# Attention phase: score and max PSUM buffers regrouped into rings of three single banks, with score and exp semaphores counted per head

A Trainium2 kernel in raw Bass, reviewed for correctness before it was run.

## The reference

~~~python
import numpy as np
import jax
import jax.numpy as jnp
def _softmax(x, axis=-1):
    return jax.nn.softmax(x, axis=axis)
def _gelu(x):
    return jax.nn.gelu(x, approximate=True)
def _silu(x):
    return jax.nn.silu(x)
def _sigmoid(x):
    return jax.nn.sigmoid(x)
def _layernorm(x, axis=-1, eps=1e-05):
    m = jnp.mean(x, axis=axis, keepdims=True)
    v = jnp.var(x, axis=axis, keepdims=True)
    return (x - m) / jnp.sqrt(v + eps)
def _scatter_add(tgt, idx, src, axis=0):
    return tgt.at[idx].add(src)
def _segment_sum(src, seg, n):
    return jax.ops.segment_sum(src, seg, n)
kernel_name = 'mk_seq_preln_d1_jaxref_r4_bbcf32'
def setup_inputs(seed: int=0):
    np.random.seed(seed)
    _w = jnp.asarray
    def _L0_attn_setup():
        import jax, jax.numpy as jnp
        import numpy as np
        B, S, D_IN = (2, 512, 512)
        D_OUT, DL, H = (512, 128, 16)
        DH = D_OUT // H
        key = jax.random.key(seed)
        ks = jax.random.split(key, 20)
        g = lambda k, shp: jax.random.normal(k, shp, dtype=jnp.float32) * 0.02
        return {'x': jax.random.normal(ks[0], (B, S, D_IN), dtype=jnp.float32), 'wq_w': g(ks[1], (D_IN, D_OUT)), 'wq_b': g(ks[2], (D_OUT,)), 'wk_w': g(ks[3], (D_IN, D_OUT)), 'wk_b': g(ks[4], (D_OUT,)), 'wkl_w': g(ks[5], (D_OUT, DL)), 'wkl_b': g(ks[6], (DL,)), 'wv_w': g(ks[7], (D_IN, D_OUT)), 'wv_b': g(ks[8], (D_OUT,)), 'wvl_w': g(ks[9], (D_OUT, DL)), 'wvl_b': g(ks[10], (DL,)), 'upk_w': g(ks[11], (H, DL, DH)), 'upk_b': g(ks[12], (H, DH)), 'upv_w': g(ks[13], (H, DL, DH)), 'upv_b': g(ks[14], (H, DH)), 'wo_w': g(ks[15], (D_OUT, D_OUT)), 'wo_b': g(ks[16], (D_OUT,))}
    _L0_attn_in = _L0_attn_setup()
    def _L0_ffn_setup():
        import jax, jax.numpy as jnp
        import numpy as np
        NUM_EXPERTS = 8
        TOP_K = 2
        ROUTED_SCALE = 1.0
        D_MODEL = 512
        D_FFN = 352
        key = jax.random.key(seed)
        ks = jax.random.split(key, 8)
        s = 0.02
        return {'hidden_states': jax.random.normal(ks[0], (2, 256, D_MODEL), jnp.float32), 'gate_w': jax.random.normal(ks[1], (NUM_EXPERTS, D_MODEL), jnp.float32) * s, 'w_gate': jax.random.normal(ks[2], (NUM_EXPERTS, D_MODEL, D_FFN), jnp.float32) * s, 'w_up': jax.random.normal(ks[3], (NUM_EXPERTS, D_MODEL, D_FFN), jnp.float32) * s, 'w_down': jax.random.normal(ks[4], (NUM_EXPERTS, D_FFN, D_MODEL), jnp.float32) * s, 'sw_gate': jax.random.normal(ks[5], (D_MODEL, D_FFN), jnp.float32) * s, 'sw_up': jax.random.normal(ks[6], (D_MODEL, D_FFN), jnp.float32) * s, 'sw_down': jax.random.normal(ks[7], (D_FFN, D_MODEL), jnp.float32) * s}
    _L0_ffn_in = _L0_ffn_setup()
    _d = {'L0_attn_x': _L0_attn_in['x'], 'L0_attn_wq_w': _L0_attn_in['wq_w'], 'L0_attn_wq_b': _L0_attn_in['wq_b'], 'L0_attn_wk_w': _L0_attn_in['wk_w'], 'L0_attn_wk_b': _L0_attn_in['wk_b'], 'L0_attn_wkl_w': _L0_attn_in['wkl_w'], 'L0_attn_wkl_b': _L0_attn_in['wkl_b'], 'L0_attn_wv_w': _L0_attn_in['wv_w'], 'L0_attn_wv_b': _L0_attn_in['wv_b'], 'L0_attn_wvl_w': _L0_attn_in['wvl_w'], 'L0_attn_wvl_b': _L0_attn_in['wvl_b'], 'L0_attn_upk_w': _L0_attn_in['upk_w'], 'L0_attn_upk_b': _L0_attn_in['upk_b'], 'L0_attn_upv_w': _L0_attn_in['upv_w'], 'L0_attn_upv_b': _L0_attn_in['upv_b'], 'L0_attn_wo_w': _L0_attn_in['wo_w'], 'L0_attn_wo_b': _L0_attn_in['wo_b'], 'L0_ffn_gate_w': _L0_ffn_in['gate_w'], 'L0_ffn_w_gate': _L0_ffn_in['w_gate'], 'L0_ffn_w_up': _L0_ffn_in['w_up'], 'L0_ffn_w_down': _L0_ffn_in['w_down'], 'L0_ffn_sw_gate': _L0_ffn_in['sw_gate'], 'L0_ffn_sw_up': _L0_ffn_in['sw_up'], 'L0_ffn_sw_down': _L0_ffn_in['sw_down']}
    _x0 = _d['L0_attn_x']
    _d['L0_attn_x'] = jax.random.normal(jax.random.fold_in(jax.random.key(seed), 1), (2, 2048, 512), dtype=_x0.dtype)
    del _x0
    return _d
def reference(L0_attn_x, L0_attn_wq_w, L0_attn_wq_b, L0_attn_wk_w, L0_attn_wk_b, L0_attn_wkl_w, L0_attn_wkl_b, L0_attn_wv_w, L0_attn_wv_b, L0_attn_wvl_w, L0_attn_wvl_b, L0_attn_upk_w, L0_attn_upk_b, L0_attn_upv_w, L0_attn_upv_b, L0_attn_wo_w, L0_attn_wo_b, L0_ffn_gate_w, L0_ffn_w_gate, L0_ffn_w_up, L0_ffn_w_down, L0_ffn_sw_gate, L0_ffn_sw_up, L0_ffn_sw_down):
    def _L0_attn_ref(x, wq_w, wq_b, wk_w, wk_b, wkl_w, wkl_b, wv_w, wv_b, wvl_w, wvl_b, upk_w, upk_b, upv_w, upv_b, wo_w, wo_b):
        import jax, jax.numpy as jnp
        import numpy as np
        B, S, D_IN = (2, 512, 512)
        D_OUT, DL, H = (512, 128, 16)
        DH = D_OUT // H
        b, s, _ = x.shape
        k_lat = (x @ wk_w + wk_b) @ wkl_w + wkl_b
        v_lat = (x @ wv_w + wv_b) @ wvl_w + wvl_b
        q = (x @ wq_w + wq_b).reshape(b, s, H, DH).transpose(0, 2, 1, 3)
        k = jnp.einsum('bsl,hld->bhsd', k_lat, upk_w) + upk_b[None, :, None, :]
        v = jnp.einsum('bsl,hld->bhsd', v_lat, upv_w) + upv_b[None, :, None, :]
        scores = jnp.einsum('bhqd,bhkd->bhqk', q, k) / jnp.sqrt(jnp.float32(DH))
        causal = jnp.tril(jnp.ones((s, s), dtype=bool))
        scores = jnp.where(causal[None, None], scores, -jnp.inf)
        attn = jax.nn.softmax(scores, axis=-1)
        out = jnp.einsum('bhqk,bhkd->bhqd', attn, v)
        out = out.transpose(0, 2, 1, 3).reshape(b, s, D_OUT)
        return out @ wo_w + wo_b
    def _L0_ffn_ref(hidden_states, gate_w, w_gate, w_up, w_down, sw_gate, sw_up, sw_down):
        import jax, jax.numpy as jnp
        import numpy as np
        NUM_EXPERTS = 8
        TOP_K = 2
        ROUTED_SCALE = 1.0
        D_MODEL = 512
        D_FFN = 352
        B, S, D = hidden_states.shape
        x = hidden_states.reshape(-1, D)
        T = x.shape[0]
        logits = jnp.einsum('td,ed->te', x.astype(jnp.float32), gate_w)
        probs = jax.nn.softmax(logits, axis=-1)
        topk_w, topk_ids = jax.lax.top_k(probs, TOP_K)
        topk_w = topk_w / jnp.sum(topk_w, axis=-1, keepdims=True)
        gates = jnp.zeros((T, NUM_EXPERTS), jnp.float32).at[jnp.arange(T)[:, None], topk_ids].add(topk_w)
        gates = gates.astype(x.dtype)
        g = jnp.einsum('td,edf->etf', x, w_gate)
        u = jnp.einsum('td,edf->etf', x, w_up)
        h = jax.nn.silu(g) * u
        down = jnp.einsum('etf,efd->etd', h, w_down)
        routed = jnp.einsum('te,etd->td', gates, down)
        routed = routed * ROUTED_SCALE
        shared = jax.nn.silu(x @ sw_gate) * (x @ sw_up) @ sw_down
        out = routed + shared
        return out.reshape(B, S, D)
    x = L0_attn_x
    x = x + _L0_attn_ref(_layernorm(x, axis=-1), L0_attn_wq_w, L0_attn_wq_b, L0_attn_wk_w, L0_attn_wk_b, L0_attn_wkl_w, L0_attn_wkl_b, L0_attn_wv_w, L0_attn_wv_b, L0_attn_wvl_w, L0_attn_wvl_b, L0_attn_upk_w, L0_attn_upk_b, L0_attn_upv_w, L0_attn_upv_b, L0_attn_wo_w, L0_attn_wo_b)
    x = x + _L0_ffn_ref(_layernorm(x, axis=-1), L0_ffn_gate_w, L0_ffn_w_gate, L0_ffn_w_up, L0_ffn_w_down, L0_ffn_sw_gate, L0_ffn_sw_up, L0_ffn_sw_down)
    return x
_drawn_inputs = setup_inputs
def setup_inputs(seed=0):
    import zlib
    import numpy as np
    out = dict(_drawn_inputs(seed))
    spreads = {}
    factors = {'L0_attn_wq_w': 8.0,
     'L0_attn_wq_b': 8.0,
     'L0_attn_wk_w': 8.0,
     'L0_attn_wk_b': 200.0,
     'L0_attn_wkl_w': 8.0,
     'L0_attn_wkl_b': 200.0,
     'L0_attn_wv_w': 8.0,
     'L0_attn_wv_b': 8.0,
     'L0_attn_wvl_w': 8.0,
     'L0_attn_wvl_b': 30.317,
     'L0_attn_upk_w': 8.0,
     'L0_attn_upk_b': 200.0,
     'L0_attn_upv_w': 8.0,
     'L0_attn_upv_b': 48.72,
     'L0_attn_wo_w': 5.837,
     'L0_attn_wo_b': 81.669,
     'L0_ffn_gate_w': 8.0,
     'L0_ffn_w_gate': 8.0,
     'L0_ffn_w_up': 8.0,
     'L0_ffn_w_down': 8.0,
     'L0_ffn_sw_gate': 8.0,
     'L0_ffn_sw_up': 8.0,
     'L0_ffn_sw_down': 8.0}
    for name, (base, spread) in spreads.items():
        noise = np.random.default_rng([zlib.crc32(name.encode()), seed]).standard_normal(out[name].shape)
        drawn = base * np.exp(spread * noise) if base else spread * noise
        out[name] = jnp.asarray(drawn.astype(out[name].dtype))
    for name, factor in factors.items():
        out[name] = (out[name] * factor).astype(out[name].dtype)
    return out
~~~

## The kernel before

This version passed the check below.

Parts that the change does not touch are left out, as marked.

~~~python
from contextlib import ExitStack
import concourse.bass as bass
from concourse import mybir
F32 = mybir.dt.float32
F32R = mybir.dt.float32r
I32 = mybir.dt.int32
U32 = mybir.dt.uint32
ALU = mybir.AluOpType
ACT = mybir.ActivationFunctionType
AX = mybir.AxisListType
P = 128
BATCH, SEQ, D = 2, 2048, 512
T = BATCH * SEQ
H, DH, DL = 16, 32, 128
KD = D // P
CH = 512
NCH = T // CH
CPB = SEQ // CH
TPC = CH // P
EPS = 1e-5
E = 8
F = 352
FS = [(0, P), (P, P), (2 * P, F - 2 * P)]
NF = len(FS)
NT = T // P
class Alloc:
    def __init__(self, nc, ctx):
        self.nc, self.ctx = nc, ctx
    def sb(self, name, shape, dt=F32):
        return self.ctx.enter_context(self.nc.sbuf_tensor(name, shape, dt))
    def bank(self, name, cols=512, dt=F32):
        return self.ctx.enter_context(self.nc.psum_tensor(name, [P, cols], dt))
    def sem(self, name):
        return self.ctx.enter_context(self.nc.semaphore(name))
# ... lines 35 to 50 left out
def phase_project(nc, x, w, scratch):
    with ExitStack() as ctx:
# ... lines 53 to 74 left out
        vo = al.sb("a_vo", [P, TPC, D])
        tb = [al.bank(f"a_tb{n}") for n in range(KD)]
        ob = [al.bank(f"a_ob{n}") for n in range(4)]
        s_kv = al.sem("a_wk_wv_in")
        s_w = al.sem("a_weights_in")
# ... lines 80 to 98 left out
        s_out = al.sem("a_bank_read")
        s_st = al.sem("a_stored")
        s_free = al.sem("a_stage_free")
        NP = 2 + KD + KD + TPC
        Q0, K0, V0 = 2, 2 + KD, 2 + 2 * KD
        with nc.Block() as block:
            @block.sync
            def _(sp):
                with nc.allow_non_contiguous_dma(reason="bias columns"):
                    for n, name in ((1, "wk_w"), (2, "wv_w"), (0, "wq_w")):
                        sp.dma_start(wstage[:, n], w[name].rearrange("(k p) n -> p k n", p=P)).then_inc(s_kv if n else s_w, 16)
                    for n, name in enumerate(("wkl_w", "wvl_w")):
                        sp.dma_start(lat[:, n], w[name].rearrange("(k p) n -> p k n", p=P)).then_inc(s_w, 16)
# ... lines 112 to 120 left out
                def store(c):
                    rows = "(k p) t -> p k t"
                    sp.wait_ge(s_out, c * NP + K0)
                    sp.dma_start(scratch["qh"][c].rearrange(rows, p=P), f32(qh[:])).then_inc(s_st, 16)
                    sp.dma_start(scratch["ql"][c].rearrange(rows, p=P), f32(ql[:])).then_inc(s_st, 16)
                    sp.wait_ge(s_out, c * NP + V0)
                    sp.dma_start(scratch["kh"][c].rearrange(rows, p=P), f32(kh[:])).then_inc(s_st, 16)
                    sp.dma_start(scratch["kl"][c].rearrange(rows, p=P), f32(kl[:])).then_inc(s_st, 16)
                    sp.wait_ge(s_out, c * NP + NP)
                    sp.dma_start(scratch["v"][c].rearrange("(t p) n -> p t n", p=P), vo[:]).then_inc(s_st, 16)
                    sp.wait_ge(s_st, c * 80 + 80)
                    sp.nop().then_inc(s_free, 1)
                with sp.Fori(0, NCH) as c:
# ... lines 134 to 150 left out
            def _(act):
# ... lines 152 to 167 left out
                def high(c, js, first=False):
                    for j in js:
                        if j == Q0 and not first:
                            act.wait_ge(s_free, c)
                        act.wait_ge(s_mm, c * NP + j + 1)
                        dst, bias = (
                            (lh[:, j], bcol[:, 4, 2 + j:3 + j]) if j < Q0 else
                            (qh[:, j - Q0], bcol[:, 0, j - Q0:j - Q0 + 1]) if j < K0 else
                            (kh[:, j - K0], bcol[:, 3, j - K0:j - K0 + 1]))
                        act.activation(dst, ob[j % 4][:], ACT.Identity, bias=bias).then_inc(s_hi, 1)
# ... lines 178 to 188 left out
            def _(v):
# ... lines 190 to 208 left out
                def low(c, js):
                    for j in js:
                        if j < V0:
                            v.wait_ge(s_hi, c * V0 + j + 1)
                            dst, hi, bias = (
                                (ll[:, j], lh[:, j], bcol[:, 4, 2 + j:3 + j]) if j < Q0 else
                                (ql[:, j - Q0], qh[:, j - Q0], bcol[:, 0, j - Q0:j - Q0 + 1]) if j < K0 else
                                (kl[:, j - K0], kh[:, j - K0], bcol[:, 3, j - K0:j - K0 + 1]))
                            ins = v.scalar_tensor_tensor(out=dst, in0=ob[j % 4][:], scalar=bias, in1=f32(hi), op0=ALU.add, op1=ALU.subtract)
                        else:
                            v.wait_ge(s_mm, c * NP + j + 1)
                            ins = v.tensor_tensor(vo[:, j - V0], ob[j % 4][:], vb[:], ALU.add)
# ... lines 221 to 240 left out
            def _(pe):
# ... lines 242 to 271 left out
                def products(c, js, first=False):
                    for j in js:
                        if not (first and j < 4):
                            pe.wait_ge(s_out, c * NP + (j - 3 if j >= 4 else -((NP - 1 - j) % 4)))
                        bank = ob[j % 4][:]
                        if j < K0:
                            if j == 0:
                                pe.wait_ge(s_xl, c * KD + KD)
                            for k in range(KD):
                                wh, wl = ((fh[:, j, k], fl[:, j, k]) if j < Q0 else
                                          (wqh[:, k, (j - Q0) * P:(j - Q0 + 1) * P], wql[:, k, (j - Q0) * P:(j - Q0 + 1) * P]))
                                ins = mm3(nc, bank, wh, wl, xh[:, k], xl[:, k], k == 0, k == KD - 1)
                        elif j < V0:
                            m = j - K0
                            ins = mm3(nc, bank, uh[:, 0, m * P:(m + 1) * P], ul[:, 0, m * P:(m + 1) * P], lh[:, 0], ll[:, 0], True, True)
                        else:
                            t = j - V0
                            ins = mm3(nc, bank, lh[:, 1, t * P:(t + 1) * P], ll[:, 1, t * P:(t + 1) * P], uh[:, 1], ul[:, 1], True, True)
                        ins.then_inc(s_mm, 1)
                pe.wait_ge(s_split, 5)
# ... lines 292 to 300 left out
GPB = H // 4
NG = BATCH * GPB
HG = 4
PAIRS = 2
NQ = SEQ // CH
SCALE = 1.0 / DH ** 0.5
POOL_TILES = ((), (0, 1, 2, 4, 5), (0, 1, 2, 4, 5, 7, 8), (0, 1, 2, 4, 5, 7, 8, 10, 11, 12))
FINISH = (2, 4, 4, 2)
KRING = 6
# ... lines 310 to 317 left out
def key_chunk_before(it, j):
    before = NQ * it + j - KRING
    return divmod(before, NQ) if before >= 0 else None
def attention_plan(units, steps, first_step):
    stream, pending, turn_at = [], None, {}
# ... lines 323 to 353 left out
    for u, (it, q) in enumerate(units):
        at = 0
        if it:
            at = first_step[u - NQ + 1] + 5
            kb = key_chunk_before(it, q)
            if kb is not None:
                at = max(at, first_step[NQ * kb[0] + NQ - 1] + 2 * TPC * (kb[1] + 1) + 5)
        released.append(at)
    due = [max(first_step[u] - 6, 0) for u in range(len(units))]
    start = turn_at[0] + 1
    upto, pos = [], start
    for n in range(len(steps)):
        slope = 0.0
        for u in range(len(units)):
            if turn_at[u] >= pos:
                slope = max(slope, (total[turn_at[u] + 1] - total[pos]) / max(rooms[due[u]] - rooms[n], 1400))
        upto_cost = slope * (rooms[n + 1] - rooms[n]) + (total[pos] if n == 0 else carry)
        while pos < len(stream) and total[pos] + costs[pos] / 2 < upto_cost:
            if stream[pos][0] == "max" and released[stream[pos][1]] > n:
                upto_cost = total[pos]
                break
# ... lines 375 to 378 left out
    for n in range(len(steps)):
        for i in range(upto[n - 1] if n else start, upto[n]):
            if stream[i][0] == "turn":
                turn_step[stream[i][1]] = n
# ... lines 383 to 391 left out
        self.rin = al.sb("rin", [P, KD, CH])
def load_attention(dma, scratch, c, ahead):
    return dma(ahead.oin[:], scratch["oT"][bass.ds(c, 1)].rearrange("c (k p) t -> p (c k) t", p=P))
def load_rows(dma, x, c, xin):
    return dma(xin[:], x[bass.ds(c * CH, CH), :].rearrange("(t p) n -> p t n", p=P))
def load_reciprocals(dma, scratch, c, ahead):
    loads = []
    for j in range(H // KD):
        src = scratch["rsum"][bass.ds(c, 1), bass.ds(j, 1), :]
        src = bass.AP(src.tensor, src.offset, [[0, DH], [H // KD * CH, KD], [1, CH]])
        loads.append(dma(ahead.rin[j * DH:(j + 1) * DH], src))
    return loads
def batch_rows(scratch, name, b):
    return scratch[name][b * CPB:(b + 1) * CPB].rearrange("c h t -> (c h) t")
def phase_attention(nc, x, w, scratch, ahead):
    units, steps, first_step = attention_steps()
    stream, start, upto, turn_at, turn_step = attention_plan(units, steps, first_step)
    NS, NU = len(steps), len(units)
    NPB, NST, NMX = 8, 2, 2
    KR = HG * DH - DH
    MROW = KR
    maxes_before = [0]
    for what in stream:
        maxes_before.append(maxes_before[-1] + (what[0] == "max"))
    pool_ops, one_ops = [], []
    for n, (u, q, kt, p) in enumerate(steps):
        if kt in POOL_TILES[q]:
            if kt != POOL_TILES[q][0]:
                pool_ops.append(n)
        elif p:
            one_ops.append(n)
    summed = [u for u, (it, q) in enumerate(units) if POOL_TILES[q]]
    def masked(n):
        u, q, kt, p = steps[n]
        return TPC * PAIRS * u + PAIRS * (kt - TPC * q) + p
    def item_shares(n):
        here, there = upto[n - 1] if n else start, upto[n]
        return [here + (there - here) * k // 3 for k in range(4)]
    def pool_count(n):
# ... lines 431 to 442 left out
    def unit_ending(n, offset):
        for u in range(NU):
            if first_step[u + 1] + (offset[units[u][1]] if isinstance(offset, tuple) else offset) == n:
                return u
        return None
    with ExitStack() as ctx:
        al = Alloc(nc, ctx)
        ident = al.sb("b_ident", [P, P])
        ones = al.sb("b_ones", [P, DH])
        qb = al.sb("b_q", [MROW + 1, HG, SEQ], F32R)
        kb = al.sb("b_k", [MROW + 1, HG, KRING * CH], F32R)
        vbuf = al.sb("b_v", [P, SEQ // P, HG * DH])
        pt = [al.sb(f"b_pt{n}", [P, 2, CH]) for n in range(NPB)]
        acc = [al.sb(f"b_acc{n}", [P, HG, CH]) for n in range(2)]
        mpart = [al.sb(f"b_mpart{n}", [P, TPC, HG, NQ]) for n in range(2)]
        mt = [al.sb(f"b_mt{n}", [P, TPC, MROW + 1]) for n in range(2)]
        rows = [al.sb(f"b_rows{n}", [MROW + 1, CH], F32R) for n in range(2)]
        ost = [al.sb(f"b_ost{n}", [P, CH]) for n in range(2)]
        sst = [al.sb(f"b_sst{n}", [P, CH]) for n in range(2)]
        sooner = al.sb("b_sooner", [P, P])
        later = al.sb("b_later", [P, CH])
        unread = [al.sb(f"b_unread{n}", [P, CH], mybir.dt.bfloat16) for n in range(2)]
        stb = [al.bank(f"b_st{n}", 2 * CH) for n in range(NST)]
        mxb = [al.bank(f"b_mx{n}") for n in range(NMX)]
        ob, sb = al.bank("b_ob"), al.bank("b_sb")
        sums, rsum = al.sb("b_sums", [CPB * H, CH]), al.sb("b_rsum", [CPB * H, CH])
        s_cst = al.sem("b_constants_made")
        s_set = al.sem("b_buffers_set")
        s_ahead = al.sem("b_weights_in")
        s_sum = al.sem("b_sums_in")
        s_rec = al.sem("b_reciprocals_made")
        s_rst = al.sem("b_reciprocals_stored")
        s_first = al.sem("b_chunk_in")
        s_q = [al.sem(f"b_q{j}_in") for j in range(NQ)]
        s_k = [[al.sem(f"b_k{j}_in{n}") for n in range(2)] for j in range(NQ)]
        s_v = [al.sem(f"b_v{j}_in") for j in range(NQ)]
        s_item = al.sem("b_item_made")
        s_red = al.sem("b_partial_max")
        s_mcol = al.sem("b_max_columns")
        s_turn = al.sem("b_max_rows")
        s_row = [al.sem(f"b_row{j}_in") for j in range(NQ)]
        s_st = al.sem("b_scores_made")
        s_msk = al.sem("b_scores_masked")
        s_exp = al.sem("b_exp_made")
        s_pv = al.sem("b_values_used")
        s_one = al.sem("b_ones_used")
# ... lines 489 to 494 left out
        NCST = 7
        NSET = 3
        with nc.Block() as block:
            @block.gpsimd
            def _(g):
# ... lines 500 to 503 left out
                                pattern=[[1, P]], channel_multiplier=-1).then_inc(s_cst, 1)
                g.memset(ones[:], 1.0).then_inc(s_cst, 1)
                g.memset(later[:], 0.0).then_inc(s_cst, 1)
                g.wait_ge(s_cst, 6)
                g.affine_select(out=later[:, CH - P:], in_=later[:, CH - P:], compare_op=ALU.is_ge, fill=-1e30, base=0,
                                pattern=[[-1, P]], channel_multiplier=1).then_inc(s_cst, 1)
                for i, n in enumerate(pool_ops):
                    u, q, kt, p = steps[n]
                    f = summed.index(u)
                    out = acc[f % 2][:, 2 * p:2 * p + 2]
                    lo = max(kt - TPC * q, 0) * P
                    so_far = out
                    if kt == POOL_TILES[q][1]:
                        so_far = pt[(n - PAIRS * (kt - POOL_TILES[q][0])) % NPB][:]
                        if f >= 2:
                            g.wait_ge(s_fin, f - 1)
                    else:
                        g.wait_ge(s_add, i - 1)
                    g.wait_ge(s_exp, n + 1)
                    if kt == POOL_TILES[q][1]:
                        assert lo == 0
                    g.tensor_tensor(out[:, :, lo:], so_far[:, :, lo:], pt[n % NPB][:, :, lo:], ALU.add).then_inc(s_add, 1)
            @block.sync
            def _(sp):
                def load_q(it, j):
                    b, g = divmod(it, GPB)
                    for n, name in enumerate(("qh", "ql", "qh")):
                        src = scratch[name][b * CPB + j, g * P:(g + 1) * P, :].rearrange("(h d) t -> d h t", h=HG)
                        sp.dma_start(f32(qb[n * DH:(n + 1) * DH, :, j * CH:(j + 1) * CH]), src).then_inc(s_q[j], 16)
                def load_k(it, j):
                    b, g = divmod(it, GPB)
                    at = key_slot(it, j) * CH
                    for n, name in enumerate(("kh", "kh", "kl")):
                        src = scratch[name][b * CPB + j, g * P:(g + 1) * P, :].rearrange("(h d) t -> d h t", h=HG)
                        sp.dma_start(f32(kb[n * DH:(n + 1) * DH, :, at:at + CH]), src).then_inc(s_k[j][it % 2], 16)
                def load_v(it, j):
                    b, g = divmod(it, GPB)
                    src = scratch["v"][b * CPB + j, :, g * P:(g + 1) * P].rearrange("(t k) d -> k t d", k=P)
                    sp.dma_start(vbuf[:, TPC * j:TPC * (j + 1), :], src).then_inc(s_v[j], 16)
                def turn_rows(u):
                    it, q = units[u]
                    sp.wait_ge(s_turn, u + 1)
                    src = f32(rows[u % 2][0:MROW + 1:DH, :])
                    sp.dma_start(f32(qb[MROW:MROW + 1, :, q * CH:(q + 1) * CH]), src).then_inc(s_row[q], 16)
                def store_out(u):
                    it, q = units[u]
# ... lines 550 to 562 left out
                            sp.dma_start(ahead.gw[:, k], w["gate_w"][:, k * P:(k + 1) * P].rearrange("e p -> p e")).then_inc(s_ahead, 16)
                    load_ffn(sp.dma_start, FfnRaw(ahead.raw), w["sw_gate"], w["sw_up"], w["sw_down"], s_ahead)
                for j in range(NQ):
                    load_q(0, j)
                    load_k(0, j)
                    if j == 0:
                        load_v(0, 0)
                for j in range(1, NQ):
                    load_v(0, j)
                load_k(1, 0)
                load_k(1, 1)
                turn_rows(0)
                for n in range(NS):
                    u, q, kt, p = steps[n]
                    it = units[u][0]
                    if n and kt == 0 and p == 0:
                        jt, j = units[u - 1]
                        if jt + 1 < NG:
                            sp.wait_ge(s_st, n)
                            load_q(jt + 1, j)
                        later = NQ * jt + j + KRING
                        if j == NQ - 1 and later < NG * NQ:
                            load_k(*divmod(later, NQ))
                    if q == NQ - 1 and kt % TPC == 0 and p == 0 and kt:
                        later = NQ * it + kt // TPC - 1 + KRING
                        if later < NG * NQ:
                            sp.wait_ge(s_st, n)
                            load_k(*divmod(later, NQ))
                    for s in range(NU):
                        if turn_step.get(s) == n:
                            turn_rows(s)
                    at = n - 4
                    if at >= 0:
                        vu, vq, vkt, vp = steps[at]
                        if vq == NQ - 1 and vkt % TPC == TPC - 1 and vp and units[vu][0] + 1 < NG:
                            sp.wait_ge(s_pv, (at + 1) // 2)
                            load_v(units[vu][0] + 1, vkt // TPC)
                    done = unit_ending(n, 3)
                    if done is not None:
                        store_out(done)
                    done = unit_ending(n, tuple(f + 2 for f in FINISH))
                    if done is not None:
                        store_sums(done)
                    if n == first_step[NQ * (NG - 3)]:
                        load_weights()
# ... lines 608 to 617 left out
                        for ins in load_reciprocals(sp.dma_start, scratch, 0, ahead):
                            ins.then_inc(s_first, 16)
                store_out(NU - 1)
                store_sums(NU - 1)
                sp.wait_ge(s_first, 16 * (1 + H // KD))
                sp.wait_ge(s_ahead, 16 * (2 + KD + 4))
                for k in range(2):
                    sp.wait_ge(s_ost[k], 16 * NU // 2)
                    sp.wait_ge(s_sst[k], 16 * NU // 2)
            @block.vector
            def _(v):
                def partial_max(i):
                    _, u, t, h, c = stream[i]
                    q = units[u][1]
                    w = min(CH, (TPC * q + t + 1) * P - c * CH)
                    v.wait_ge(s_item, i + 1)
                    part = mpart[u % 2][:, t, h, c:c + 1]
                    if c == q:
                        v.tensor_tensor_reduce(unread[i % 2][:, 0:w], mxb[i % NMX][:, 0:w], later[:, CH - w:], 1.0, -3e38,
                                               ALU.add, ALU.max, part).then_inc(s_red, 1)
                    else:
                        v.tensor_reduce(part, mxb[i % NMX][:, 0:w], AX.X, ALU.max).then_inc(s_red, 1)
                    if (t, h, c) == (TPC - 1, HG - 1, q):
                        v.wait_ge(s_red, maxes_before[i + 1])
                        v.tensor_reduce(mt[u % 2][:, :, 0:MROW + 1:DH], mpart[u % 2][:, :, :, 0:q + 1],
                                        AX.X, ALU.max, negate=True).then_inc(s_mcol, 1)
                v.memset(f32(kb[MROW:MROW + 1]), 1.0).then_inc(s_set, 1)
                for n in range(2):
                    v.memset(mt[n][:], 0.0).then_inc(s_set, 1)
                v.wait_ge(s_set, NSET)
                v.wait_ge(s_cst, NCST)
                for i in range(start):
                    if stream[i][0] == "max":
                        partial_max(i)
                def mask(n):
                    u, q, kt, p = steps[n]
                    d = kt - TPC * q
                    block = stb[n % NST][:].rearrange("k (h q) -> k h q", h=2)[:, :, d * P:(d + 1) * P]
                    v.wait_ge(s_st, n + 1)
                    v.tensor_tensor(block, block, sooner[:].unsqueeze(1).to_broadcast([P, 2, P]), ALU.add).then_inc(s_msk, 1)
                for n in range(NS):
                    here, _, some, there = item_shares(n)
                    for i in range(here, some):
                        if stream[i][0] == "max":
                            partial_max(i)
                    if steps[n][2] >= TPC * steps[n][1]:
                        mask(n)
                    for i in range(some, there):
                        if stream[i][0] == "max":
                            partial_max(i)
                    if n == first_step[NQ * NG - 2]:
                        v.wait_ge(s_sum, 16)
                        v.reciprocal(rsum[:], sums[:]).then_inc(s_rec, 1)
            @block.scalar
            def _(act):
                def exps(n):
                    u, q, kt, p = steps[n]
                    lo = max(kt - TPC * q, 0) * P
                    if kt >= TPC * q:
                        act.wait_ge(s_msk, masked(n) + 1)
                    else:
                        act.wait_ge(s_st, n + 1)
                    before = n - NPB
                    if before >= 0:
                        act.wait_ge(s_pv, before // 2 + 1)
                        if steps[before][2] in POOL_TILES[steps[before][1]]:
                            act.wait_ge(s_add, pool_count(before))
                        else:
                            act.wait_ge(s_one, ones_count(before))
                    act.activation(pt[n % NPB][:, :, lo:], stb[n % NST][:].rearrange("k (h q) -> k h q", h=2)[:, :, lo:],
                                   ACT.Exp, scale=SCALE).then_inc(s_exp, 1)
                def copy_rows(u):
                    act.wait_ge(s_item, turn_at[u] + 1)
                    if u >= 2:
                        act.wait_ge(s_row[units[u - 2][1]], 16 * (units[u - 2][0] + 1))
                    act.activation(rows[u % 2][:], mxb[turn_at[u] % NMX][0:MROW + 1, :], ACT.Copy).then_inc(s_turn, 1)
                def read_out(u):
                    act.wait_ge(s_pv, first_step[u + 1] // 2)
                    if u >= 2:
                        act.wait_ge(s_ost[u % 2], 16 * (u // 2))
                    act.activation(ost[u % 2][:], ob[:], ACT.Copy).then_inc(s_oev, 1)
                def read_sums(u):
                    if u in summed:
                        act.wait_ge(s_fin, summed.index(u) + 1)
                    else:
                        act.wait_ge(s_one, ones_total(u))
                    if u >= 2:
                        act.wait_ge(s_sst[u % 2], 16 * (u // 2))
                    act.activation(sst[u % 2][:], sb[:], ACT.Copy).then_inc(s_sev, 1)
# ... lines 707 to 721 left out
            def _(pe):
                def item(i):
                    what = stream[i]
                    bank = mxb[i % NMX]
                    if i >= NMX:
                        if stream[i - NMX][0] == "max":
                            pe.wait_ge(s_red, maxes_before[i - NMX + 1])
                        else:
                            pe.wait_ge(s_turn, stream[i - NMX][1] + 1)
                    if what[0] == "max":
                        _, u, t, h, c = what
                        it, q = units[u]
                        w = min(CH, (TPC * q + t + 1) * P - c * CH)
                        if (t, h, c) == (0, 0, 0):
                            pe.wait_ge(s_q[q], 48 * (it + 1))
                        if (t, h) == (0, 0) and c == q:
                            pe.wait_ge(s_k[c][it % 2], 48 * (it // 2 + 1))
                        at = key_slot(it, c) * CH
                        ins = pe.matmul(bank[:, 0:max(w, 2 * P)], qb[0:KR, h, q * CH + t * P:q * CH + (t + 1) * P],
                                        kb[0:KR, h, at:at + max(w, 2 * P)], start=True, stop=True)
                        ins.then_inc(s_item, 1)
                    else:
                        u = what[1]
                        pe.wait_ge(s_mcol, u + 1)
                        for t in range(TPC):
                            ins = pe.transpose(bank[0:MROW + 1, t * P:(t + 1) * P], mt[u % 2][:, t, :], ident[:])
                        ins.then_inc(s_item, 1)
                def score(n, j):
                    u, q, kt, p = steps[n]
                    it = units[u][0]
                    d = kt - TPC * q
                    lo = min(max(d, 0) * P, 2 * P)
                    if j == 0:
                        if n >= NST:
                            pe.wait_ge(s_exp, n - NST + 1)
                        if kt == 0 and p == 0:
                            pe.wait_ge(s_row[q], 16 * (it + 1))
                    at = key_slot(it, kt // TPC) * CH + kt % TPC * P
                    h = 2 * p + j
                    ins = pe.matmul(stb[n % NST][:, j * CH + lo:(j + 1) * CH], kb[:, h, at:at + P],
                                    qb[:, h, q * CH + lo:(q + 1) * CH], start=True, stop=True)
                    if j:
                        ins.then_inc(s_st, 1)
                def values(m):
                    u, q, kt, _ = steps[2 * m]
                    it = units[u][0]
                    lo = max(kt - TPC * q, 0) * P
                    pe.wait_ge(s_exp, 2 * m + 2)
                    if kt == 0 and u:
                        pe.wait_ge(s_oev, u)
                    if q == kt // TPC and kt % TPC == 0:
                        pe.wait_ge(s_v[q], 16 * (it + 1))
                    for h in range(HG):
                        ins = pe.matmul(ob[h * DH:(h + 1) * DH, lo:], vbuf[:, kt, h * DH:(h + 1) * DH],
                                        pt[(2 * m + h // 2) % NPB][:, h % 2, lo:],
                                        start=(kt == 0), stop=(kt == TPC * q + TPC - 1))
                    ins.then_inc(s_pv, 1)
                def count_ones(m):
                    u, q, kt, _ = steps[2 * m]
                    if kt in POOL_TILES[q]:
                        return
                    lo = max(kt - TPC * q, 0) * P
                    begin = min(k for k in range(TPC * (q + 1)) if k not in POOL_TILES[q])
                    if kt == begin and u:
                        pe.wait_ge(s_sev, u)
                    for h in range(HG):
                        ins = pe.matmul(sb[h * DH:(h + 1) * DH, lo:], ones[:],
                                        pt[(2 * m + h // 2) % NPB][:, h % 2, lo:],
                                        start=(kt == begin), stop=(kt == TPC * q + TPC - 1 and not POOL_TILES[q]))
                    ins.then_inc(s_one, 1)
                def finish(u):
# ... lines 793 to 801 left out
                for n in range(NS):
                    here, *some = item_shares(n)
                    score(n, 0)
                    for i in range(here, some[0]):
                        item(i)
                    if n % 2 and n >= 3:
                        values((n - 3) // 2)
                        count_ones((n - 3) // 2)
# ... lines 810 to 814 left out
                    done = unit_ending(n, FINISH)
                    if done is not None and done in summed:
                        finish(done)
                values(NS // 2 - 1)
# ... lines 819 to 834 left out
def load_ffn(dma, wt, gate, up, down, sem):
# ... lines 836 to 838 left out
    dma(wt.d[0:FS[-1][1], NF - 1], down[(NF - 1) * P:F]).then_inc(sem, 16)
def gate_up(nc, bank, wt, which, f, xh, xl):
    lo, w = FS[f]
    for k in range(KD):
        ins = mm3(nc, bank[0:w, :], wt.guh[:, which, k, lo:lo + w], wt.gul[:, which, k, lo:lo + w],
                  xh[:, k], xl[:, k], k == 0, k == KD - 1)
    return ins
def down(nc, bank, wt, hh, hl, t, slices=range(NF)):
    for f in slices:
        w = FS[f][1]
        ins = mm3(nc, bank, hh[0:w, f, t * P:(t + 1) * P], hl[0:w, f, t * P:(t + 1) * P],
                  wt.dh[0:w, f], wt.dl[0:w, f], f == 0, f == NF - 1)
    return ins
def phase_shared(nc, x, scratch, ahead):
    with ExitStack() as ctx:
# ... lines 854 to 877 left out
        lg = al.sb("c_lg", [P, TPC, E])
        ab = [al.bank(f"c_ab{n}") for n in range(2)]
        lb = al.bank("c_lb")
        fb = [al.bank(f"c_fb{n}") for n in range(5)]
        s_vpass, s_gpass, s_ppass = al.sem("c_vector_passed"), al.sem("c_pool_passed"), al.sem("c_tensor_passed")
        s_cst = al.sem("c_constants_made")
# ... lines 884 to 917 left out
        with nc.Block() as block:
# ... lines 919 to 978 left out
            def _(act):
# ... lines 980 to 1006 left out
                act.activation(wt.guh[:], wt.gu[:], ACT.Copy).then_inc(s_wh, 1)
                for raw, hi, lo in wt.down_parts():
                    act.activation(hi, raw, ACT.Copy).then_inc(s_wh, 1)
                x_high(0)
# ... lines 1011 to 1024 left out
            def _(v):
# ... lines 1026 to 1080 left out
                v.tensor_tensor(wt.gul[:], wt.gu[:], f32(wt.guh[:]), ALU.subtract).then_inc(s_wl, 1)
                for raw, hi, lo in wt.down_parts():
                    v.tensor_tensor(lo, raw, f32(hi), ALU.subtract).then_inc(s_wl, 1)
                residual(0, first=True)
                norm(0, first=True)
# ... lines 1086 to 1108 left out
            def _(pe):
                NFB = 2 * NF + TPC
# ... lines 1111 to 1140 left out
                def hidden(c, f, first=False):
                    for which in range(2):
                        n = 2 * f + which
                        if n >= 5:
                            pe.wait_ge(s_sg, c * NF + (n - 5) // 2 + 1)
                        elif n and not first:
                            pe.wait_ge(s_acc, (c - 1) * TPC + n)
                        elif not first:
# ... lines 1149 to 1183 left out
SLOTS = 512
NB = (2 * T + E * (SLOTS - 1)) // SLOTS
TPB = SLOTS // P
def phase_route(nc, keep, w, scratch):
    with ExitStack() as ctx:
        al = Alloc(nc, ctx)
        NC = NB * TPB
# ... lines 1191 to 1215 left out
        at_col = [al.sb(f"d_at_column{n}", [P, NT, NC]) for n in range(2)]
        pre, tob = al.bank("d_pre"), al.bank("d_totals")
        idb = al.bank("d_idb")
        s_in = al.sem("d_logits_in")
        s_w = al.sem("d_weights_in")
# ... lines 1221 to 1227 left out
        NCST = 9
        with nc.Block() as block:
            @block.vector
            def _(v):
# ... lines 1232 to 1238 left out
                def over(ap, n, axis):
                    return ap.unsqueeze(axis).to_broadcast([P, n, E] if axis == 1 else [P, ap.shape[1], n])
                v.wait_ge(s_cst, NCST)
                v.wait_ge(s_in, 16)
                src = lg
                for n in range(2):
                    step(v.tensor_reduce(m[n][:], src[:], AX.X, ALU.max), "max2" if n else None)
                    step(v.tensor_tensor(a[:], src[:], over(m[n][:], E, 2), ALU.is_equal))
                    step(v.tensor_tensor(b2[:], a[:], rank[:], ALU.mult))
                    step(v.tensor_reduce(r[:], b2[:], AX.X, ALU.max))
                    step(v.tensor_tensor(oh[n][:], b2[:], over(r[:], E, 2), ALU.is_equal))
                    if n == 0:
                        step(v.scalar_tensor_tensor(out=both[:], in0=oh[0][:], scalar=-3e38, in1=lg[:], op0=ALU.mult, op1=ALU.add))
                        src = both
                step(v.tensor_tensor(both[:], oh[0][:], oh[1][:], ALU.add), "both")
# ... lines 1254 to 1318 left out
            def _(act):
                act.wait_ge(s_v, marks["gap"])
                act.activation(ex[:], ex[:], ACT.Exp).then_inc(s_ex, 1)
            @block.tensor
            def _(pe):
# ... lines 1324 to 1341 left out
def phase_experts(nc, keep, w, scratch):
    with ExitStack() as ctx:
# ... lines 1344 to 1355 left out
        WP = 4
# ... lines 1357 to 1379 left out
        with nc.Block() as block:
# ... lines 1381 to 1444 left out
            def _(v):
                def split(b, n, some):
                    for j, (raw, hi, lo) in list(enumerate(parts(n)))[some]:
                        v.wait_ge(s_wh, b * WP + j + 1)
                        v.tensor_tensor(lo, raw, f32(hi), ALU.subtract).then_inc(s_wl, 1)
                def x_low(b, n, ks):
                    for k in ks:
# ... lines 1452 to 1504 left out
def phase_combine(nc, keep, scratch, out):
    RING = 4
# ... lines 1507 to 1555 left out
INS = ['L0_attn_x', 'L0_attn_wq_w', 'L0_attn_wq_b', 'L0_attn_wk_w', 'L0_attn_wk_b', 'L0_attn_wkl_w', 'L0_attn_wkl_b',
# ... lines 1557 to 1559 left out
def program(nc, ins, out):
    w = {n.split("_", 2)[2]: ap for n, ap in ins.items()}
    x = ins['L0_attn_x'].rearrange("b s d -> (b s) d")
    def dram(name, shape, dt=F32):
        return nc.dram_tensor(name, shape, dt, kind="Internal").ap()
# ... lines 1565 to 1590 left out
_OUTS = [((BATCH, SEQ, D), 'float32')]
def kernel(**inputs):
# ... lines 1593 to 1598 left out
    for name in INS:
        a = _np.ascontiguousarray(inputs[name])
        arrays[f"in_{name}_dram"] = a
        ins[name] = nc.dram_tensor(f"in_{name}_dram", a.shape, _mybir.dt.from_np(a.dtype), kind="ExternalInput").ap()
    shape, dtype = _OUTS[0]
    out = nc.dram_tensor("out_0_dram", shape, _mybir.dt.from_np(_np.dtype(dtype)), kind="ExternalOutput").ap()
# ... lines 1605 to 1608 left out
~~~

## The change

The change divides the eight PSUM banks of the attention phase differently: three single-bank score slots, three row-max slots, and the two output banks. Scores and exps then move one head at a time through a ring indexed by `(2 * n + j) % NST`, so the tensor engine can refill a bank once that head's exp has read it. The third max bank lets row-max items run further ahead of the vector engine. All waits on `s_st` and `s_exp` are rescaled from steps to heads, and the causal mask still covers both heads of a step in one instruction through a stepped slice.

~~~diff
--- before.py
+++ after.py
@@ -406,9 +406,9 @@
 def phase_attention(nc, x, w, scratch, ahead):
     units, steps, first_step = attention_steps()
     stream, start, upto, turn_at, turn_step = attention_plan(units, steps, first_step)
     NS, NU = len(steps), len(units)
-    NPB, NST, NMX = 8, 2, 2
+    NPB, NST, NMX = 8, 3, 3
     KR = HG * DH - DH
     MROW = KR
     maxes_before = [0]
     for what in stream:
@@ -460,10 +460,10 @@
         ost = [al.sb(f"b_ost{n}", [P, CH]) for n in range(2)]
         sst = [al.sb(f"b_sst{n}", [P, CH]) for n in range(2)]
         sooner = al.sb("b_sooner", [P, P])
         later = al.sb("b_later", [P, CH])
-        unread = [al.sb(f"b_unread{n}", [P, CH], mybir.dt.bfloat16) for n in range(2)]
-        stb = [al.bank(f"b_st{n}", 2 * CH) for n in range(NST)]
+        unread = [al.sb(f"b_unread{n}", [P, CH], mybir.dt.bfloat16) for n in range(NMX)]
+        stb = al.bank("b_st", NST * CH)[:].rearrange("k (n q) -> k n q", n=NST)
         mxb = [al.bank(f"b_mx{n}") for n in range(NMX)]
         ob, sb = al.bank("b_ob"), al.bank("b_sb")
         sums, rsum = al.sb("b_sums", [CPB * H, CH]), al.sb("b_rsum", [CPB * H, CH])
         s_cst = al.sem("b_constants_made")
@@ -518,9 +518,9 @@
                         if f >= 2:
                             g.wait_ge(s_fin, f - 1)
                     else:
                         g.wait_ge(s_add, i - 1)
-                    g.wait_ge(s_exp, n + 1)
+                    g.wait_ge(s_exp, 2 * n + 2)
                     if kt == POOL_TILES[q][1]:
                         assert lo == 0
                     g.tensor_tensor(out[:, :, lo:], so_far[:, :, lo:], pt[n % NPB][:, :, lo:], ALU.add).then_inc(s_add, 1)
             @block.sync
@@ -577,17 +577,17 @@
                     it = units[u][0]
                     if n and kt == 0 and p == 0:
                         jt, j = units[u - 1]
                         if jt + 1 < NG:
-                            sp.wait_ge(s_st, n)
+                            sp.wait_ge(s_st, 2 * n)
                             load_q(jt + 1, j)
                         later = NQ * jt + j + KRING
                         if j == NQ - 1 and later < NG * NQ:
                             load_k(*divmod(later, NQ))
                     if q == NQ - 1 and kt % TPC == 0 and p == 0 and kt:
                         later = NQ * it + kt // TPC - 1 + KRING
                         if later < NG * NQ:
-                            sp.wait_ge(s_st, n)
+                            sp.wait_ge(s_st, 2 * n)
                             load_k(*divmod(later, NQ))
                     for s in range(NU):
                         if turn_step.get(s) == n:
                             turn_rows(s)
@@ -632,9 +632,9 @@
                     w = min(CH, (TPC * q + t + 1) * P - c * CH)
                     v.wait_ge(s_item, i + 1)
                     part = mpart[u % 2][:, t, h, c:c + 1]
                     if c == q:
-                        v.tensor_tensor_reduce(unread[i % 2][:, 0:w], mxb[i % NMX][:, 0:w], later[:, CH - w:], 1.0, -3e38,
+                        v.tensor_tensor_reduce(unread[i % NMX][:, 0:w], mxb[i % NMX][:, 0:w], later[:, CH - w:], 1.0, -3e38,
                                                ALU.add, ALU.max, part).then_inc(s_red, 1)
                     else:
                         v.tensor_reduce(part, mxb[i % NMX][:, 0:w], AX.X, ALU.max).then_inc(s_red, 1)
                     if (t, h, c) == (TPC - 1, HG - 1, q):
@@ -651,10 +651,11 @@
                         partial_max(i)
                 def mask(n):
                     u, q, kt, p = steps[n]
                     d = kt - TPC * q
-                    block = stb[n % NST][:].rearrange("k (h q) -> k h q", h=2)[:, :, d * P:(d + 1) * P]
-                    v.wait_ge(s_st, n + 1)
+                    one, two = sorted((2 * n + j) % NST for j in range(2))
+                    block = stb[:, one:two + 1:two - one, d * P:(d + 1) * P]
+                    v.wait_ge(s_st, 2 * n + 2)
                     v.tensor_tensor(block, block, sooner[:].unsqueeze(1).to_broadcast([P, 2, P]), ALU.add).then_inc(s_msk, 1)
                 for n in range(NS):
                     here, _, some, there = item_shares(n)
                     for i in range(here, some):
@@ -672,21 +673,21 @@
             def _(act):
                 def exps(n):
                     u, q, kt, p = steps[n]
                     lo = max(kt - TPC * q, 0) * P
-                    if kt >= TPC * q:
-                        act.wait_ge(s_msk, masked(n) + 1)
-                    else:
-                        act.wait_ge(s_st, n + 1)
                     before = n - NPB
                     if before >= 0:
                         act.wait_ge(s_pv, before // 2 + 1)
                         if steps[before][2] in POOL_TILES[steps[before][1]]:
                             act.wait_ge(s_add, pool_count(before))
                         else:
                             act.wait_ge(s_one, ones_count(before))
-                    act.activation(pt[n % NPB][:, :, lo:], stb[n % NST][:].rearrange("k (h q) -> k h q", h=2)[:, :, lo:],
-                                   ACT.Exp, scale=SCALE).then_inc(s_exp, 1)
+                    for j in range(2):
+                        if kt >= TPC * q:
+                            act.wait_ge(s_msk, masked(n) + 1)
+                        else:
+                            act.wait_ge(s_st, 2 * n + j + 1)
+                        act.activation(pt[n % NPB][:, j, lo:], stb[:, (2 * n + j) % NST, lo:], ACT.Exp, scale=SCALE).then_inc(s_exp, 1)
                 def copy_rows(u):
                     act.wait_ge(s_item, turn_at[u] + 1)
                     if u >= 2:
                         act.wait_ge(s_row[units[u - 2][1]], 16 * (units[u - 2][0] + 1))
@@ -750,24 +751,21 @@
                     u, q, kt, p = steps[n]
                     it = units[u][0]
                     d = kt - TPC * q
                     lo = min(max(d, 0) * P, 2 * P)
-                    if j == 0:
-                        if n >= NST:
-                            pe.wait_ge(s_exp, n - NST + 1)
-                        if kt == 0 and p == 0:
-                            pe.wait_ge(s_row[q], 16 * (it + 1))
+                    if 2 * n + j >= NST:
+                        pe.wait_ge(s_exp, 2 * n + j - NST + 1)
+                    if kt == 0 and p == 0 and j == 0:
+                        pe.wait_ge(s_row[q], 16 * (it + 1))
                     at = key_slot(it, kt // TPC) * CH + kt % TPC * P
                     h = 2 * p + j
-                    ins = pe.matmul(stb[n % NST][:, j * CH + lo:(j + 1) * CH], kb[:, h, at:at + P],
-                                    qb[:, h, q * CH + lo:(q + 1) * CH], start=True, stop=True)
-                    if j:
-                        ins.then_inc(s_st, 1)
+                    pe.matmul(stb[:, (2 * n + j) % NST, lo:], kb[:, h, at:at + P],
+                              qb[:, h, q * CH + lo:(q + 1) * CH], start=True, stop=True).then_inc(s_st, 1)
                 def values(m):
                     u, q, kt, _ = steps[2 * m]
                     it = units[u][0]
                     lo = max(kt - TPC * q, 0) * P
-                    pe.wait_ge(s_exp, 2 * m + 2)
+                    pe.wait_ge(s_exp, 4 * m + 4)
                     if kt == 0 and u:
                         pe.wait_ge(s_oev, u)
                     if q == kt // TPC and kt % TPC == 0:
                         pe.wait_ge(s_v[q], 16 * (it + 1))
~~~

## The check

The check is the build for the chip, then a run in the instruction-level simulator with its race detector on. The run must end, and the outputs must be finite and agree with the reference within bounds. The ways it can end:

A. it passes
B. a data race: two accesses to the same memory (SBUF, PSUM or DRAM) that nothing orders, a PSUM bank conflict among them
C. a semaphore race: a wait that different increments can meet, or an increment or clear that is not ordered with a wait and can change what the wait sees
D. deadlock or hang: instructions wait on each other for ever, whether the build finds the cycle, the simulator stops, or the run times out
E. NaN or inf turns up in an output or on the way
F. wrong values: finite, but they differ from the reference by more than the check allows
G. a read of memory that was never written or still holds another tile's data, or an access out of bounds
H. the build refuses the kernel: no space, an operand or instruction that the hardware rules do not allow, or a check of the builder such as low-precision accumulation
I. the chip stops the program with an error

## The review, before the run

**Space.** PSUM held 2×2 + 2 + 1 + 1 = 8 banks and now holds 3 + 3 + 1 + 1 = 8. `unread` grows from two to three tiles, 1 KiB more per partition. The visible attention buffers come to about 162 KiB. The `ahead` buffers, sized from their loads, add about 43 KiB. The Trainium skill's SBUF page gives about 208 KiB usable, so roughly 3 KiB remains. `ahead` is partly left out, so this rests on an estimate.

**Score ring.** Let e = 2n+j.
- The tensor engine writes bank e%3 after `pe.wait_ge(s_exp, 2 * n + j - NST + 1)`, that is s_exp ≥ e−2, so exp e−3 has finished reading that bank.
- An unmasked exp waits for `s_st` ≥ e+1, exactly its own score.
- A masked exp waits for `s_msk`, still one increment per masked step. The mask waits for `s_st` ≥ 2n+2, so both heads are written.

**Mask slice.** The sorted pairs repeat over n%3 as (0,1), (0,2), (1,2). The slices are 0:2:1, 0:3:2 and 1:3:1, each selecting two banks. Swapped head order does not matter, because the same `sooner` is added to both.

**Least trusted place.** For the pair (0,2) the pattern steps over bank 1. Meanwhile the scalar engine may read e=2n−1 from bank 1, or the tensor engine may write e=2n+2 there, and nothing orders either with the mask. Byte by byte and bank by bank the accesses are disjoint. A detector that took the bounding range would report a conflict. However, `load_q` already writes strided chunks of `qb` interleaved with chunks the tensor engine reads, and the earlier version passed. That suggests exact footprints, at least for SBUF.

**Rescaled consumers.**
- Pool waits for 2n+2, both heads of step n.
- `values(m)` waits for 4m+4, all four exps of steps 2m and 2m+1.
- The sync loads wait for 2n, all scores before step n.
- The final `values` needs 2·NS, and the scalar engine produces 2·NS.
- With NS = 640 the semaphores reach 1280. `s_item` already reached about 1312 before the change.

**`pt` reuse.** The waits on `s_pv`, `s_add` and `s_one` now come before both halves instead of after the score wait. The set of conditions is the same. Values and Pool both wait for both heads, so a half-filled tile is never consumed.

**Max ring.** `mxb`, `copy_rows` and the item waits all use NMX. Item i waits for the reader of i−3, which is looser than before. `unread[i % NMX]` keeps its write-after-write order: vector op i waits on item i, and item i waited on `s_red` for i−3. Leaving `unread` at two tiles would have broken this.

**Deadlock.** The new edge is score(n,1) waiting for exp(n−1,0).
- That exp needs at most mask(n−1), the scores and items of step n−1, and pt users of step n−9. The tensor-engine work among these precedes score(n,1) on that engine.
- The mask needs both scores of its step, and the second needs only the first exp of the step before, so no cycle forms.
- `read_out` waits on values issued at `first_step[u+1]+1`. The visible order puts `values` before the second score.
- `finish` at `FINISH` offsets follows score(n,1), which needs exp(n−1,0). A cycle would need `read_sums` before exps(n−1). That placement is left out, but the store at `FINISH`+2 and the `s_sev` wait in `count_ones` fit a read around exps(n).

**Shapes and reads.** Score output and moving operand are both CH−lo columns. Exp starts at or after the first written column. The mask block lies inside the written columns. Each matmul stays in one bank with `start=True`.

**Numerics.** The arithmetic per element is unchanged. Only the grouping of instructions differs.

Chances: A 82%, B 7%, C 1%, D 4%, E 0.5%, F 1%, G 0.5%, H 3.5%, I 0.5%.

Forecast: A

## The result

The version passed the check.

## An earlier try

An earlier version of this change failed with a data race:

~~~text
RaceCondition: Single-core race (core 0)
WRITE(b_unread0) without proper synchronization with prior op WRITE(b_unread0) which is DVE instruction #249, but this WRITE is only synchronized with DVE instructions through #248.
Prior Instruction I-2480 : DVE TENSOR_TENSOR_REDUCE_ADD_MAX wait:S[b_item_made]>=1 out=[dt.bfloat16@b_unread0_set:[[512, 128], [1, 128]], dt.float32@b_mpart0_set:[[64, 128], [1, 1]]] in=[dt.float32@b_mx0_set:[[512, 128], [1, 128]], dt.float32@b_later_set+384:[[512, 128], [1, 128]], -300000000000000000000000000000000000000, 1] isa_opcode=174 verify=True op_name=TENSOR_TENSOR_REDUCE_ADD_MAX rd1_en=True subdim=0 shape=CustomDveShape.TTSS imm2=0.0 row=1 perf_max=0 stateful=False 
Current Instruction I-2484 : DVE TENSOR_TENSOR_REDUCE_ADD_MAX wait:S[b_item_made]>=3 out=[dt.bfloat16@b_unread0_set:[[512, 128], [1, 128]], dt.float32@b_mpart0_set+8:[[64, 128], [1, 1]]] in=[dt.float32@b_mx2_set:[[512, 128], [1, 128]], dt.float32@b_later_set+384:[[512, 128], [1, 128]], -300000000000000000000000000000000000000, 1] isa_opcode=174 verify=True op_name=TENSOR_TENSOR_REDUCE_ADD_MAX rd1_en=True subdim=0 shape=CustomDveShape.TTSS imm2=0.0 row=1 perf_max=0 stateful=False 
~~~

From that version to this one:

~~~diff
--- before.py
+++ after.py
@@ -455,19 +455,19 @@
         pt = [al.sb(f"b_pt{n}", [P, 2, CH]) for n in range(NPB)]
         acc = [al.sb(f"b_acc{n}", [P, HG, CH]) for n in range(2)]
         mpart = [al.sb(f"b_mpart{n}", [P, TPC, HG, NQ]) for n in range(2)]
         mt = [al.sb(f"b_mt{n}", [P, TPC, MROW + 1]) for n in range(2)]
         rows = [al.sb(f"b_rows{n}", [MROW + 1, CH], F32R) for n in range(2)]
         ost = [al.sb(f"b_ost{n}", [P, CH]) for n in range(2)]
         sst = [al.sb(f"b_sst{n}", [P, CH]) for n in range(2)]
         sooner = al.sb("b_sooner", [P, P])
         later = al.sb("b_later", [P, CH])
-        unread = [al.sb(f"b_unread{n}", [P, CH], mybir.dt.bfloat16) for n in range(2)]
+        unread = [al.sb(f"b_unread{n}", [P, CH], mybir.dt.bfloat16) for n in range(NMX)]
         stb = al.bank("b_st", NST * CH)[:].rearrange("k (n q) -> k n q", n=NST)
         mxb = [al.bank(f"b_mx{n}") for n in range(NMX)]
         ob, sb = al.bank("b_ob"), al.bank("b_sb")
         sums, rsum = al.sb("b_sums", [CPB * H, CH]), al.sb("b_rsum", [CPB * H, CH])
         s_cst = al.sem("b_constants_made")
         s_set = al.sem("b_buffers_set")
         s_ahead = al.sem("b_weights_in")
         s_sum = al.sem("b_sums_in")
         s_rec = al.sem("b_reciprocals_made")
@@ -627,19 +627,19 @@
             @block.vector
             def _(v):
                 def partial_max(i):
                     _, u, t, h, c = stream[i]
                     q = units[u][1]
                     w = min(CH, (TPC * q + t + 1) * P - c * CH)
                     v.wait_ge(s_item, i + 1)
                     part = mpart[u % 2][:, t, h, c:c + 1]
                     if c == q:
-                        v.tensor_tensor_reduce(unread[i % 2][:, 0:w], mxb[i % NMX][:, 0:w], later[:, CH - w:], 1.0, -3e38,
+                        v.tensor_tensor_reduce(unread[i % NMX][:, 0:w], mxb[i % NMX][:, 0:w], later[:, CH - w:], 1.0, -3e38,
                                                ALU.add, ALU.max, part).then_inc(s_red, 1)
                     else:
                         v.tensor_reduce(part, mxb[i % NMX][:, 0:w], AX.X, ALU.max).then_inc(s_red, 1)
                     if (t, h, c) == (TPC - 1, HG - 1, q):
                         v.wait_ge(s_red, maxes_before[i + 1])
                         v.tensor_reduce(mt[u % 2][:, :, 0:MROW + 1:DH], mpart[u % 2][:, :, :, 0:q + 1],
                                         AX.X, ALU.max, negate=True).then_inc(s_mcol, 1)
                 v.memset(f32(kb[MROW:MROW + 1]), 1.0).then_inc(s_set, 1)
                 for n in range(2):
~~~

## Which parts matter

Each of these was run through the same check:

- the change without its part at lines 581 to 589 (from `sp.wait_ge(s_st, n)`) of the kernel before: failed with a data race ("RaceCondition: Single-core race (core 0) / READ(b_q) without proper synchronization with prior op WRITE(b_q) that updates b_q0_in to 64, but this READ only waited on b_q0_in >= 48. The prior op is SDMA packets on HWDGE queue of SP (qSPDynamicHW) engines 0,1,2,3,4,5,6,7,8,9,10,11,12,13,14,15 (#90 on engine 0). / Prior Instruction I-1990 :  SP DMACopy wait:S[b_scores_made]>=8 out=[dt.float32@b_q_set:[[8192, 32], [2048, 4], [1, 512]]] in=[dt.float32@scr_qh_set+65536:[[512, 32], [16384, 4], [1, 512]]] queue=qSPDynamicHW mode=Copy oob_is_err=True cce_op=AluOp")
- the change without its part at lines 676 to 688 (from `if kt >= TPC * q:`) of the kernel before: was refused by the build ("AssertionError: activation partition size mismatch: AP[0] has 128 partitions, AP[1] has 3 partitions /   line 1575, in program: phase_attention(nc, x, w, scratch, ahead) /   line 672, in phase_attention: @block.scalar")
- the change without its part at lines 754 to 769 (from `if j == 0:`) of the kernel before: was refused by the build ("AssertionError: matmul output partition dimension mismatch: expected 128 (lhsT free dimension), but got 3 /   line 1578, in program: phase_attention(nc, x, w, scratch, ahead) /   line 722, in phase_attention: @block.tensor")

## Why

**Max scratch tiles.** `partial_max(i)` writes `unread[i % NMX]`, and the previous write of that tile can only be from item i−3 or earlier. What orders the two is a chain through the tensor engine. `item(i)` first waits for the reader of `mxb` at i−3, by `pe.wait_ge(s_red, maxes_before[i - NMX + 1])` or by `s_turn`, and the vector engine waits `v.wait_ge(s_item, i + 1)`. The scratch ring must therefore be at least as long as the bank ring.

The earlier try decides this. It had three banks but kept `unread[i % 2]`. The reported writes wait for `b_item_made` ≥ 1 and ≥ 3, so they are items 0 and 2. Item 2 uses `b_mx2` and, since 2 < 3, waits for no reader. Nothing then ordered its write to `b_unread0` after the first, although both run on the vector engine. With two banks, item 2 would have waited for the reduction of item 0. No printed line reads this tile, yet the race still fails the check.

**Reload of the queries.** Every score matmul now increments `s_st`, two per step. `sp.wait_ge(s_st, 2 * n)` therefore means that all scores before step n are done.

The run that kept `sp.wait_ge(s_st, n)` failed with a race on `b_q`. Unit 0 has 4 key tiles × 2 pairs = 8 steps, so the first reload comes at n = 8, and the reported copy waits for `b_scores_made` ≥ 8. In the new units that covers steps 0 to 3 only. Steps 4 to 7 may still be reading the chunk being overwritten. The excerpt does not name the reading instruction.

**Score ring.** Let e = 2n+j. Score e waits for `s_exp` ≥ e−2, so the exp of e−3, the last reader of bank e % 3, is done. Unmasked exps wait for `s_st` ≥ e+1. Masked exps wait for `s_msk`, which still rises once per masked step, and the mask waits for `s_st` ≥ 2n+2, so both heads are in PSUM.

**Mask over two of three banks.** The pairs are (0,1), (0,2), (1,2) for n % 3 = 0, 1, 2. `sorted` keeps the slice step positive: 0:2:1, 0:3:2, 1:3:1. For (0,2) the middle bank may be in use by exp 2n−1 or score 2n+2, and nothing orders those with the mask. They touch a different bank. The pass is consistent with a detector that follows the stepped pattern instead of its span. No message states how it treats the pattern.

**Probability tiles.** Pool waits for `2 * n + 2` and `values(m)` for `4 * m + 4`, so neither reads a tile of which only one head is written. Keeping the old counts there would admit reads too early by the same arithmetic as for `s_st`; that was not run.

**Layout.** `stb` is now one [128, 3, 512] view. The runs that kept the old exp or old score code were refused by the build, because `stb[n % NST]` there selects along the partition axis and leaves 3 partitions. These runs show that the code must match the layout. They say nothing about the new waits.

**Progress, space and numbers.** Score (n,1) now waits for exp (n−1,0). That exp depends on step n−1's scores and mask, and on `pt` users of step n−9. The tensor-engine work among these stands earlier on that engine, and the simulated run ended. The banks come to 3+3+1+1 = 8, and the build accepted the SBUF total. Each element is computed by the same operations as before.

**Not settled.** No run isolates the waits on `s_exp`, the mask slice or the order of the left-out lines. They rest on the counting above and on the pass as a whole.

## On a chip

The Trainium skill's PSUM page says that two engines in the same bank and 32-partition quadrant at once raise an error and can spoil data, so on a chip the score ring rests on the per-bank order that the code's waits give. The SBUF page reports PSUM accesses with a later step of one 2 KiB row as measured; the mask's step of two banks for the pair (0,2) is not among those cases. No chip run is shown.

## The review in hindsight

The forecast was right. Runs bear out two of its steps. The first tied `unread` to the bank ring and said "Leaving `unread` at two tiles would have broken this", which is exactly how the earlier try failed. The second checked the rescaled waits against the new increments: "The sync loads wait for 2n, all scores before step n". The run with the old wait there raced on `b_q`.

The place it trusted least, the mask stepping over bank 1, was a fair doubt. The review separated what the accesses touch from what a detector might do, and argued from the interleaved `qb` chunks that the earlier version had already passed. The pass agrees with that argument but does not prove how the detector treats PSUM patterns. Its SBUF estimate, with about 3 KiB to spare, was marked as an estimate; the build's acceptance settles that it fits, not the margin. No real flaw shows.

## What to carry to other kernels

When a ring gets deeper, list every other buffer that was safe only because of the old depth. Here a scratch tile indexed modulo 2 was kept in order by a wait on the bank ring, and it raced once that ring had three banks, even with both writes on one engine. When a semaphore begins to count finer units, rescale every wait on it on every engine, the DMA queue included: a stale wait is met early and can let a load overwrite data still being read.
